# Edge-sort address step of a three-layer graph kernel: semaphore signalling and link counts in the Vector engine's ranking loop

A Trainium2 kernel in raw Bass, reviewed for correctness before it was run.

## The reference

~~~python
import numpy as np
import jax
import jax.numpy as jnp
def _softmax(x, axis=-1):
    return jax.nn.softmax(x, axis=axis)
def _gelu(x):
    return jax.nn.gelu(x, approximate=True)
def _silu(x):
    return jax.nn.silu(x)
def _sigmoid(x):
    return jax.nn.sigmoid(x)
def _layernorm(x, axis=-1, eps=1e-05):
    m = jnp.mean(x, axis=axis, keepdims=True)
    v = jnp.var(x, axis=axis, keepdims=True)
    return (x - m) / jnp.sqrt(v + eps)
def _scatter_add(tgt, idx, src, axis=0):
    return tgt.at[idx].add(src)
def _segment_sum(src, seg, n):
    return jax.ops.segment_sum(src, seg, n)
kernel_name = 'mk_rec_standalone_d1_rec_r8_666160'
def setup_inputs(seed: int=0):
    np.random.seed(seed)
    _w = jnp.asarray
    def _rec_inputs():
        import jax
        import jax.numpy as jnp
        _rk = jax.random.key(seed)
        r_x_ids = jax.random.randint(jax.random.fold_in(_rk, 1), (12500,), 0, 12500, jnp.int32)
        return r_x_ids
    r_x_ids = _rec_inputs()
    def _L0_rec_setup():
        import jax, jax.numpy as jnp
        import numpy as np
        N = 12500
        E = 400000
        D = 128
        NEG_SLOPE = 0.2
        def _spmm(row, col, vals, x):
            msg = vals[:, None] * x[col]
            return jax.ops.segment_sum(msg, row, num_segments=N)
        def _layer(x_prev, row, col, vals, W_a, b_a, W_b, b_b):
            h = _spmm(row, col, vals, x_prev)
            z = (h + x_prev) @ W_a.T + b_a + h * x_prev @ W_b.T + b_b
            return jnp.where(z >= 0, z, NEG_SLOPE * z)
        key = jax.random.key(seed)
        ks = jax.random.split(key, 16)
        x_ids = jnp.arange(N, dtype=jnp.int64) if jax.config.jax_enable_x64 else jnp.arange(N, dtype=jnp.int32)
        row = jax.random.randint(ks[0], (E,), 0, N)
        col = jax.random.randint(ks[1], (E,), 0, N)
        vals = jax.random.uniform(ks[2], (E,), dtype=jnp.float32)
        def xavier(k, shape):
            fan_in, fan_out = (shape[1], shape[0])
            limit = float(np.sqrt(6.0 / (fan_in + fan_out)))
            return jax.random.uniform(k, shape, jnp.float32, -limit, limit)
        emb = xavier(ks[3], (N, D))
        inp = {'x_ids': x_ids, 'row': row, 'col': col, 'vals': vals, 'emb': emb}
        names = ['W1_1', 'W1_2', 'W2_1', 'W2_2', 'W3_1', 'W3_2']
        for i, nm in enumerate(names):
            inp[nm] = xavier(ks[4 + i], (D, D))
            inp['b' + nm[1:]] = jnp.zeros((D,), jnp.float32)
        return inp
    _L0_rec_all = _L0_rec_setup()
    _L0_rec_in = {k: v for k, v in _L0_rec_all.items() if k in ('row', 'col', 'vals', 'emb', 'W1_1', 'b1_1', 'W1_2', 'b1_2', 'W2_1', 'b2_1', 'W2_2', 'b2_2', 'W3_1', 'b3_1', 'W3_2', 'b3_2')}
    del _L0_rec_all
    return {'r_x_ids': r_x_ids, 'L0_rec_row': _L0_rec_in['row'], 'L0_rec_col': _L0_rec_in['col'], 'L0_rec_vals': _L0_rec_in['vals'], 'L0_rec_emb': _L0_rec_in['emb'], 'L0_rec_W1_1': _L0_rec_in['W1_1'], 'L0_rec_b1_1': _L0_rec_in['b1_1'], 'L0_rec_W1_2': _L0_rec_in['W1_2'], 'L0_rec_b1_2': _L0_rec_in['b1_2'], 'L0_rec_W2_1': _L0_rec_in['W2_1'], 'L0_rec_b2_1': _L0_rec_in['b2_1'], 'L0_rec_W2_2': _L0_rec_in['W2_2'], 'L0_rec_b2_2': _L0_rec_in['b2_2'], 'L0_rec_W3_1': _L0_rec_in['W3_1'], 'L0_rec_b3_1': _L0_rec_in['b3_1'], 'L0_rec_W3_2': _L0_rec_in['W3_2'], 'L0_rec_b3_2': _L0_rec_in['b3_2']}
def reference(r_x_ids, L0_rec_row, L0_rec_col, L0_rec_vals, L0_rec_emb, L0_rec_W1_1, L0_rec_b1_1, L0_rec_W1_2, L0_rec_b1_2, L0_rec_W2_1, L0_rec_b2_1, L0_rec_W2_2, L0_rec_b2_2, L0_rec_W3_1, L0_rec_b3_1, L0_rec_W3_2, L0_rec_b3_2):
    import jax
    import jax.numpy as jnp
    def _L0_rec_ref(x_ids, row, col, vals, emb, W1_1, b1_1, W1_2, b1_2, W2_1, b2_1, W2_2, b2_2, W3_1, b3_1, W3_2, b3_2):
        import jax, jax.numpy as jnp
        import numpy as np
        N = 12500
        E = 400000
        D = 128
        NEG_SLOPE = 0.2
        def _spmm(row, col, vals, x):
            msg = vals[:, None] * x[col]
            return jax.ops.segment_sum(msg, row, num_segments=N)
        def _layer(x_prev, row, col, vals, W_a, b_a, W_b, b_b):
            h = _spmm(row, col, vals, x_prev)
            z = (h + x_prev) @ W_a.T + b_a + h * x_prev @ W_b.T + b_b
            return jnp.where(z >= 0, z, NEG_SLOPE * z)
        x = emb[x_ids]
        x1 = _layer(x, row, col, vals, W1_1, b1_1, W1_2, b1_2)
        x2 = _layer(x1, row, col, vals, W2_1, b2_1, W2_2, b2_2)
        x3 = _layer(x2, row, col, vals, W3_1, b3_1, W3_2, b3_2)
        return jnp.concatenate((x, x1, x2, x3), axis=1)
    y = _L0_rec_ref(r_x_ids, L0_rec_row, L0_rec_col, L0_rec_vals, L0_rec_emb, L0_rec_W1_1, L0_rec_b1_1, L0_rec_W1_2, L0_rec_b1_2, L0_rec_W2_1, L0_rec_b2_1, L0_rec_W2_2, L0_rec_b2_2, L0_rec_W3_1, L0_rec_b3_1, L0_rec_W3_2, L0_rec_b3_2)
    return y
_drawn_inputs = setup_inputs
def setup_inputs(seed=0):
    import zlib
    import numpy as np
    out = dict(_drawn_inputs(seed))
    spreads = {'L0_rec_b1_1': (0.0, 0.1),
     'L0_rec_b1_2': (0.0, 0.1),
     'L0_rec_b2_1': (0.0, 0.1),
     'L0_rec_b2_2': (0.0, 0.1),
     'L0_rec_b3_1': (0.0, 2.0),
     'L0_rec_b3_2': (0.0, 2.0)}
    factors = {'L0_rec_W1_2': 64.0}
    for name, (base, spread) in spreads.items():
        noise = np.random.default_rng([zlib.crc32(name.encode()), seed]).standard_normal(out[name].shape)
        drawn = base * np.exp(spread * noise) if base else spread * noise
        out[name] = jnp.asarray(drawn.astype(out[name].dtype))
    for name, factor in factors.items():
        out[name] = (out[name] * factor).astype(out[name].dtype)
    return out
~~~

## The kernel before

This version deadlocked:

~~~text
DeadlockException: Deadlock detected!
simulate(): machine quiescent with 18 timeline(s) still parked — deadlock:
  core 0 I-1510: parked on DeviceAcquire { device: Engine { engine: PE, component: WAIT_STAGE }, role: OTHER, parts: DeviceParts { mask: 65535, mode: 0 } }
  core 0 I-1510: parked on SemWait { wait: SyncWait { sync_type: semaphore, id: 118, ant_name: Some("onehot2_ready"), wait_mode: sem_ge_reg, wait_value: None, wait_reg: Some("PE_tmp_1507") }, receive_overhead_ns: 29 }
  core 0 I-1511: parked on DeviceAcquire { device: Engine { engine: PE, component: WAIT_STAGE }, role: OTHER, parts: DeviceParts { mask: 65535, mode: 0 } }
  core 0 I-1512: parked on DeviceAcquire { device: Engine { engine: PE, component: WAIT_STAGE }, role: OTHER, parts: DeviceParts { mask: 65535, mode: 0 } }
  core 0 I-1514: parked on DeviceAcquire { device: Engine { engine: PE, component: WAIT_STAGE }, role: OTHER, parts: DeviceParts { mask: 65535, mode: 0 } }
  core 0 I-1515: parked on DeviceAcquire { device: Engine { engine: PE, component: WAIT_STAGE }, role: OTHER, parts: DeviceParts { mask: 65535, mode: 0 } }
  core 0 I-1516: parked on DeviceAcquire { device: Engine { engine: PE, component: WAIT_STAGE }, role: OTHER, parts: DeviceParts { mask: 65535, mode: 0 } }
  core 0 I-1518: parked on DeviceAcquire { device: Engine { engine: PE, component: WAIT_STAGE }, role: OTHER, parts: DeviceParts { mask: 65535, mode: 0 } }
[cut]
~~~

~~~python
from contextlib import ExitStack
import concourse.bass as bass
from concourse import mybir
F32 = mybir.dt.float32
BF16 = mybir.dt.bfloat16
I32 = mybir.dt.int32
ALU = mybir.AluOpType
ACT = mybir.ActivationFunctionType
AX = mybir.AxisListType
P = 128
N = 12500
E = 400000
D = 128
LAYERS = 3
SLOPE = 0.2
DMA = 16
BLK = 250
NB = N // BLK
HALF = BLK // 2
COLS = E // P
GRP = 5
RING = 4
STEP = GRP * RING
TILES = -(-(COLS + NB) // STEP) * STEP
STEPS = TILES // STEP
GROUPS = TILES // GRP
LANES = 25
RANKS = COLS // LANES
BANKL = 10
SR = 5
SOUT = RANKS // SR
OHW = LANES * NB
TAB = -(-TILES // P) * P
XG = 4
XGROUPS = N // (HALF * XG)
XR = RING * GRP // XG
XOUT = XGROUPS // XR
ROUND = 12582912.0
def graph_layers(nc, ids, row, col, vals, emb, weights, biases, out):
    ctx = ExitStack()
    with ctx:
        def sb(name, shape, dt=F32):
            return ctx.enter_context(nc.sbuf_tensor(name, shape, dt))
        def sem(name):
            return ctx.enter_context(nc.semaphore(name))
        sorted_edges = nc.dram_tensor("sorted_edges", [P * TILES, 3], F32, kind="Internal").ap()
        tile_offsets = nc.dram_tensor("tile_offsets", [P, TAB // P], I32, kind="Internal").ap()
        hT = sb("hT", [P, N])
        xT = sb("xT", [P, N])
        recs = sb("recs", [P, TILES, 3])
        xg = sb("xg", [P, RING * GRP, D])
        sel = sb("sel", [P, 2 * GRP, BLK])
        oh_tab = sb("oh_tab", [P, TAB])
        ranked = sb("ranked", [P, OHW])
        idx = sb("idx", [P, RING * GRP], I32)
        addr = sb("addr", [P, SR, LANES], I32)
        place = sb("place", [P, 4, LANES])
        stage = sb("stage", [P, SR, LANES, 3])
        w_sb = sb("w_sb", [P, LAYERS, 2, D])
        bias = sb("bias", [1, 3, LAYERS, D])
        iota_w = sb("iota_w", [P, BLK])
        iota_b = sb("iota_b", [P, NB])
        iota_t = sb("iota_t", [P, TAB // P])
        layer_no = sb("layer_no", [P, LAYERS])
        ident = sb("ident", [P, P])
        ones_f = sb("ones_f", [1, P])
        ones_b = sb("ones_b", [P, P], BF16)
        zero_b = sb("zero_b", [P, P], BF16)
        before = sb("before", [P, P], BF16)
        after = sb("after", [P, P], BF16)
        ids_c = sb("ids_c", [N // HALF, HALF], I32)
        ids_f = sb("ids_f", [N // HALF, HALF])
        ids_t = sb("ids_t", [HALF, N // HALF])
        tot_b = sb("tot_b", [P, NB])
        n_tiles = sb("n_tiles", [P, NB])
        end_tile = sb("end_tile", [P, NB])
        tab_f = sb("tab_f", [P, TAB // P])
        tab_i = sb("tab_i", [P, TAB // P], I32)
        ps = ctx.enter_context(nc.psum_tensor("ps", [P, 8, 512], F32))
        flat = recs[:, :, :].rearrange("p t c -> p (t c)")
        raw_row = flat[:, 0:COLS].bitcast(I32)
        raw_col = flat[:, COLS:2 * COLS].bitcast(I32)
        raw_val = flat[:, 2 * COLS:3 * COLS]
        rloc = flat[:, 0:COLS]
        block_of = hT[:, 0:COLS]
        w_raw = hT[:, 4000:4000 + 6 * D].rearrange("p (w d) -> p w d", d=D)
        tot = hT[:, 5000:5000 + OHW].rearrange("p (b l) -> p b l", l=LANES)
        scan_a = hT[:, 6500:6500 + OHW].rearrange("p (b l) -> p b l", l=LANES)
        scan_b = hT[:, 8000:8000 + OHW].rearrange("p (b l) -> p b l", l=LANES)
        base = hT[:, 9500:9500 + OHW].rearrange("p (b l) -> p b l", l=LANES)
        base_l = hT[0:1, 11000:11000 + OHW]
        zeros = sel[:, :, :].rearrange("p s w -> p (s w)")
        ZW = TILES * 3 // 4
        assert ZW <= 2 * GRP * BLK
        oh = oh_tab[:, :].bitcast(BF16)[:, 0:SR * OHW].rearrange("p (r l b) -> p r l b", r=SR, b=NB)
        table = oh_tab[0:1, :].bitcast(I32)
        sumT = [sel[:, 0, :], sel[:, 1, :]]
        prodT = [sel[:, 2, :], sel[:, 3, :]]
        zero_blk = sel[:, 4, :]
        low = [xg[0:HALF, 0:2, :], xg[0:HALF, 2:4, :]]
        x_new = [xg[0:HALF, 4:6, :], xg[0:HALF, 6:8, :]]
        acc = ps[:, 0:3, :]
        part = [ps[:, k % GRP, BLK * (k // GRP):BLK * (k // GRP + 1)] for k in range(2 * GRP)]
        zps = [ps[0:HALF, 5, 0:2 * D].rearrange("p (h d) -> p h d", h=2),
               ps[0:HALF, 6, 0:2 * D].rearrange("p (h d) -> p h d", h=2)]
        tps = [ps[:, 7, 0:BLK], ps[:, 7, 256:256 + BLK]]
        LANE_BANKS = [(0, BANKL), (1, BANKL), (2, LANES - 2 * BANKL)]
        x_rows = out.rearrange("n (l d) -> (n l) d", d=D)
        const_ready = sem("const_ready")
        edges_in = sem("edges_in")
        ids_in = sem("ids_in")
        w_in = sem("w_in")
        zero_filled = sem("zero_filled")
        zeros_ready = sem("zeros_ready")
        dve_link = sem("dve_link")
        rank_link = sem("rank_link")
        counted = sem("counted")
        ids_float = sem("ids_float")
        ids_turned = sem("ids_turned")
        ids_ready = sem("ids_ready")
        w_turned = sem("w_turned")
        w_ready = sem("w_ready")
        rloc_ready = sem("rloc_ready")
        onehot_ready = sem("onehot_ready")
        hist_done = sem("hist_done")
        base_ready = sem("base_ready")
        onehot2_ready = sem("onehot2_ready")
        rank_ready = sem("rank_ready")
        rank_read = sem("rank_read")
        addr_ready = sem("addr_ready")
        stage_ready = sem("stage_ready")
        scattered = [sem(f"scattered{r}") for r in range(SR)]
        tab_ready = sem("tab_ready")
        tab_stored = sem("tab_stored")
        tab_in = sem("tab_in")
        recs_in = sem("recs_in")
        x0_idx = sem("x0_idx")
        x0_got = [sem(f"x0_got{q}") for q in range(XR)]
        x0_turned = sem("x0_turned")
        x0_kept = sem("x0_kept")
        x0_stored = [sem(f"x0_stored{q}") for q in range(XR)]
        idx_ready = sem("idx_ready")
        pool_groups = sem("pool_groups")
        gathered = [sem(f"gathered{g}") for g in range(RING)]
        sel_ready = sem("sel_ready")
        part_ready = sem("part_ready")
        part_added = sem("part_added")
        sum_ready = sem("sum_ready")
        prod_ready = sem("prod_ready")
        blk_zeroed = sem("blk_zeroed")
        zconst_ready = sem("zconst_ready")
        z_ready = sem("z_ready")
        low_ready = sem("low_ready")
        new_ready = sem("new_ready")
        new_turned = sem("new_turned")
        xT_ready = sem("xT_ready")
        stored = [sem(f"stored{q}") for q in range(2)]
        CONSTS = 11
        HISTCREDIT = SR
        READYCREDIT = RING
        ADDCREDIT = 2 * GRP
        block = ctx.enter_context(nc.Block())
        @block.gpsimd
        def _(pool):
            g = nc.gpsimd
            g.memset(ident[:, :], 0.0).then_inc(const_ready, 1)
            g.memset(ones_f[:, :], 1.0).then_inc(const_ready, 1)
            g.memset(ones_b[:, :], 1.0).then_inc(const_ready, 1)
            g.memset(zero_b[:, :], 0.0).then_inc(const_ready, 1)
            pool.wait_ge(const_ready, 4)
            g.affine_select(out=ident[:, :], in_=ident[:, :], compare_op=ALU.not_equal, fill=1.0,
                            base=0, pattern=[[-1, P]], channel_multiplier=1).then_inc(const_ready, 1)
            g.affine_select(out=before[:, :], in_=ones_b[:, :], compare_op=ALU.is_gt, fill=0.0,
                            base=0, pattern=[[1, P]], channel_multiplier=-1).then_inc(const_ready, 1)
            g.affine_select(out=after[:, :], in_=ones_b[:, :], compare_op=ALU.is_ge, fill=0.0,
                            base=0, pattern=[[-1, P]], channel_multiplier=1).then_inc(const_ready, 1)
            g.iota(iota_b[:, :], pattern=[[1, NB]], base=0, channel_multiplier=0,
                   allow_small_or_imprecise_dtypes=True).then_inc(const_ready, 1)
            g.iota(iota_w[:, :], pattern=[[1, BLK]], base=0, channel_multiplier=0,
                   allow_small_or_imprecise_dtypes=True).then_inc(const_ready, 1)
            g.iota(iota_t[:, :], pattern=[[1, TAB // P]], base=0, channel_multiplier=TAB // P,
                   allow_small_or_imprecise_dtypes=True).then_inc(const_ready, 1)
            g.iota(layer_no[:, :], pattern=[[1, LAYERS]], base=0, channel_multiplier=0,
                   allow_small_or_imprecise_dtypes=True).then_inc(const_ready, 1)
            pool.sem_inc(hist_done, HISTCREDIT)
            pool.sem_inc(x0_kept, 1)
            pool.sem_inc(part_ready, READYCREDIT)
            pool.sem_inc(part_added, ADDCREDIT)
            def taken_up():
                pool.sem_inc(pool_groups, 1)
            with pool.Fori(0, XOUT) as j:
                for q in range(XR):
                    pool.wait_ge(x0_idx, j * XR + (q + 1))
                    taken_up()
                    for k in range(q * XG, q * XG + XG):
                        pool.indirect_dma_start(
                            out=xg[0:HALF, k, :], out_offset=None, in_=emb,
                            in_offset=bass.IndirectOffsetOnAxis(ap=idx[0:HALF, k:k + 1], axis=0),
                        ).then_inc(x0_got[q], DMA)
            pool.wait_ge(zero_filled, 4 * DMA)
            with pool.Fori(0, SOUT) as j:
                for r in range(SR):
                    pool.wait_ge(addr_ready, j * SR + (r + 1))
                    pool.wait_ge(stage_ready, j * SR + (r + 1))
                    taken_up()
                    for k in range(LANES):
                        pool.indirect_dma_start(
                            out=sorted_edges,
                            out_offset=bass.IndirectOffsetOnAxis(ap=addr[:, r, k:k + 1], axis=0),
                            in_=stage[:, r, k, :], in_offset=None,
                        ).then_inc(scattered[r], DMA)
            for q in range(XR):
                pool.wait_ge(x0_stored[q], XOUT * DMA)
            with pool.Fori(0, LAYERS) as la:
                with pool.Fori(0, STEPS) as i:
                    for gr in range(RING):
                        pool.wait_ge(idx_ready, la * GROUPS + i * RING + (gr + 1))
                        taken_up()
                        for k in range(gr * GRP, gr * GRP + GRP):
                            pool.indirect_dma_start(
                                out=xg[:, k, :], out_offset=None, in_=x_rows,
                                in_offset=bass.IndirectOffsetOnAxis(ap=idx[:, k:k + 1], axis=0),
                            ).then_inc(gathered[gr], DMA)
                pool.wait_ge(part_added, ADDCREDIT + la * TILES + TILES)
                pool.wait_ge(part_ready, READYCREDIT + la * GROUPS + GROUPS)
                def dense_pair(j, first):
                    for q in range(2):
                        if not first:
                            pool.wait_ge(z_ready, la * NB + j * 2 + (q - 1))
                        blk = bass.ds(j * (2 * BLK) + q * BLK, BLK)
                        g.tensor_tensor(prodT[q], hT[:, blk], xT[:, blk], ALU.mult).then_inc(prod_ready, 1)
                dense_pair(0, True)
                with pool.Fori(1, NB // 2) as j:
                    dense_pair(j, False)
                for q in range(2):
                    pool.wait_ge(stored[q], la * (NB // 2 * DMA) + NB // 2 * DMA)
        @block.sync
        def _(sp):
            for k, src in enumerate((row, col, vals)):
                dst = (raw_row, raw_col, raw_val)[k]
                sp.dma_start(dst, src.rearrange("(p c) -> p c", p=P)).then_inc(edges_in, DMA)
            sp.dma_start(ids_c[:, :], ids.rearrange("(c r) -> c r", r=HALF)).then_inc(ids_in, DMA)
            for k, w in enumerate(weights):
                sp.dma_start(w_raw[:, k, :], w).then_inc(w_in, DMA)
            for k, b in enumerate(biases):
                sp.dma_start(bias[0:1, 1 + k % 2, k // 2, :], b.rearrange("(a d) -> a d", a=1)).then_inc(w_in, DMA)
            sp.wait_ge(zeros_ready, 1)
            fill = sorted_edges.rearrange("(p t) c -> p (t c)", p=P)
            for k in range(4):
                sp.dma_start(fill[:, k * ZW:(k + 1) * ZW], zeros[:, 0:ZW]).then_inc(zero_filled, DMA)
            x0_out = out.rearrange("(n k r) f -> n r k f", k=XG, r=HALF)
            with sp.Fori(0, XOUT) as j:
                for q in range(XR):
                    sp.wait_ge(x0_got[q], j * (XG * DMA) + XG * DMA)
                    sp.dma_start(x0_out[bass.ds(j * XR + q, 1), :, :, 0:D].rearrange("a r k f -> (a r) k f"),
                                 xg[0:HALF, q * XG:q * XG + XG, :]).then_inc(x0_stored[q], DMA)
            sp.wait_ge(tab_ready, 1)
            sp.dma_start(tile_offsets, tab_i[:, :]).then_inc(tab_stored, DMA)
            sp.wait_ge(tab_stored, DMA)
            for r in range(SR):
                sp.wait_ge(scattered[r], SOUT * LANES * DMA)
            sp.dma_start(recs[:, :, :], sorted_edges.rearrange("(p t) c -> p t c", p=P)).then_inc(recs_in, DMA)
            sp.wait_ge(counted, RANKS)
            sp.dma_start(table, tile_offsets.rearrange("p t -> (p t)").rearrange("(a t) -> a t", a=1)).then_inc(tab_in, DMA)
            new_out = out.rearrange("(n h r) (l d) -> n l r h d", h=2, r=HALF, d=D)
            with sp.Fori(0, LAYERS) as la:
                with sp.Fori(0, NB // 2) as j:
                    for q in range(2):
                        sp.wait_ge(new_ready, la * NB + j * 2 + (q + 1))
                        sp.dma_start(
                            new_out[bass.ds(j * 2 + q, 1), bass.ds(la + 1, 1), :, :, :].rearrange("a b r h d -> (a b r) h d"),
                            x_new[q]).then_inc(stored[q], DMA)
            for q in range(2):
                sp.wait_ge(stored[q], LAYERS * (NB // 2) * DMA)
        @block.scalar
        def _(act):
            s = nc.scalar
            act.wait_ge(const_ready, CONSTS)
            act.wait_ge(ids_ready, 1)
            def x0_index(col0, q):
                s.activation(idx[0:HALF, q * XG:q * XG + XG], ids_t[:, col0], ACT.Copy).then_inc(x0_idx, 1)
            def x0_keep(n, count):
                act.wait_ge(x0_turned, count)
                s.activation(xT[:, bass.ds(n * (XG * HALF), XG * HALF)], ps[:, 3, 0:XG * HALF], ACT.Copy).then_inc(x0_kept, 1)
            for n in range(XR - 1):
                x0_index(slice(n * XG, n * XG + XG), n)
            x0_keep(0, 1)
            x0_index(slice((XR - 1) * XG, XR * XG), XR - 1)
            with act.Fori(0, XOUT - 1) as j:
                for q in range(XR):
                    x0_keep(j * XR + (q + 1), j * XR + (q + 2))
                    act.wait_ge(x0_stored[q], j * DMA + DMA)
                    x0_index(bass.ds(j * (XR * XG) + (XR + q) * XG, XG), q)
            for n in range(XGROUPS - XR + 1, XGROUPS):
                x0_keep(n, n + 1)
            act.wait_ge(edges_in, 3 * DMA)
            act.wait_ge(rloc_ready, 1)
            def stage_records(it, r):
                c = bass.ds(it * LANES, LANES)
                s.activation(stage[:, r, :, 0], raw_col[:, c], ACT.Copy)
                s.activation(stage[:, r, :, 1], rloc[:, c], ACT.Copy)
                s.activation(stage[:, r, :, 2], raw_val[:, c], ACT.Copy).then_inc(stage_ready, 1)
            for r in range(SR):
                stage_records(r, r)
            with act.Fori(1, SOUT) as j:
                for r in range(SR):
                    act.wait_ge(scattered[r], j * (LANES * DMA))
                    stage_records(j * SR + r, r)
            act.wait_ge(recs_in, DMA)
            with act.Fori(0, LAYERS) as la:
                with act.Fori(0, STEPS) as i:
                    for gr in range(RING):
                        act.wait_ge(part_ready, la * GROUPS + i * RING + (gr + 1))
                        s.activation(idx[:, gr * GRP:gr * GRP + GRP], recs[:, bass.ds(i * STEP + gr * GRP, GRP), 0],
                                     ACT.Identity, bias=layer_no[:, bass.ds(la, 1)],
                                     scale=float(LAYERS + 1)).then_inc(idx_ready, 1)
                def dense_pair(j, first):
                    n = la * NB + j * 2
                    for q in range(2):
                        act.wait_ge(z_ready, n + (q + 1))
                        if not first:
                            act.wait_ge(new_ready, n + (q - 1))
                        s.activation(low[q], zps[q], ACT.Copy, scale=SLOPE).then_inc(low_ready, 1)
                    if first:
                        act.wait_ge(zconst_ready, la + 1)
                    for q in range(2):
                        blk = bass.ds(j * (2 * BLK) + q * BLK, BLK)
                        s.activation(hT[:, blk], zero_blk, ACT.Copy).then_inc(blk_zeroed, 1)
                    for q in range(2):
                        blk = bass.ds(j * (2 * BLK) + q * BLK, BLK)
                        act.wait_ge(new_turned, n + (q + 1))
                        s.activation(xT[:, blk], tps[q], ACT.Copy).then_inc(xT_ready, 1)
                dense_pair(0, True)
                with act.Fori(1, NB // 2) as j:
                    dense_pair(j, False)
        @block.tensor
        def _(pe):
            t = nc.tensor
            pe.wait_ge(const_ready, CONSTS)
            pe.wait_ge(w_in, 4 * LAYERS * DMA)
            for k in range(2 * LAYERS):
                last = t.transpose(ps[:, 5 + k // 4, (k % 4) * D:(k % 4 + 1) * D], w_raw[:, k, :], ident[:, :])
            last.then_inc(w_turned, 1)
            pe.wait_ge(ids_float, 1)
            t.transpose(ps[0:HALF, 7, 0:N // HALF], ids_f[:, :], ident[0:N // HALF, 0:N // HALF]).then_inc(ids_turned, 1)
            pe.wait_ge(zeros_ready, 1)
            zb = zeros.bitcast(BF16)
            for a, lanes in LANE_BANKS:
                t.matmul(acc[:, a, 0:lanes * NB], zero_b[:, :], zb[:, 0:lanes * NB], start=True, stop=True)
            def hist(it, r):
                pe.wait_ge(onehot_ready, it + 1)
                for a, lanes in LANE_BANKS:
                    last = t.matmul(acc[:, a, 0:lanes * NB], ones_b[:, :],
                                    oh[:, r, a * BANKL:a * BANKL + lanes, :].rearrange("p l b -> p (l b)"),
                                    start=False, stop=True, skip_group_check=True)
                last.then_inc(hist_done, 1)
            with pe.Fori(0, XOUT) as j:
                for q in range(XR):
                    for r in range(SR):
                        hist(j * (XR * SR) + (q * SR + r), r)
                    pe.wait_ge(x0_got[q], j * (XG * DMA) + XG * DMA)
                    pe.wait_ge(x0_kept, j * XR + (q + 1))
                    for k in range(XG):
                        last = t.transpose(ps[:, 3, k * HALF:(k + 1) * HALF], xg[0:HALF, q * XG + k, :], ident[0:HALF, 0:HALF])
                    last.then_inc(x0_turned, 1)
            pe.wait_ge(base_ready, 1)
            for a, lanes in LANE_BANKS:
                t.matmul(acc[:, a, 0:lanes * NB], ones_f[0:1, :],
                         base_l[:, a * BANKL * NB:(a * BANKL + lanes) * NB], start=True, stop=True)
            with pe.Fori(0, SOUT) as j:
                for r in range(SR):
                    pe.wait_ge(onehot2_ready, j * SR + (r + 1))
                    for stage_, lhs in enumerate((before, after)):
                        if stage_:
                            pe.wait_ge(rank_read, j * SR + (r + 1))
                        for a, lanes in LANE_BANKS:
                            last = t.matmul(acc[:, a, 0:lanes * NB], lhs[:, :],
                                            oh[:, r, a * BANKL:a * BANKL + lanes, :].rearrange("p l b -> p (l b)"),
                                            start=False, stop=True, skip_group_check=True)
                        last.then_inc(counted if stage_ else rank_ready, 1)
            pe.wait_ge(w_ready, 1)
            with pe.Fori(0, LAYERS) as la:
                with pe.Fori(0, STEPS) as i:
                    for gr in range(RING):
                        n = la * GROUPS + i * RING
                        pe.wait_ge(gathered[gr], la * (STEPS * GRP * DMA) + i * (GRP * DMA) + GRP * DMA)
                        pe.wait_ge(sel_ready, n + (gr + 1))
                        pe.wait_ge(part_added, la * TILES + i * STEP + (gr + 1) * GRP)
                        for k in range(GRP):
                            last = t.matmul(part[(gr % 2) * GRP + k], xg[:, gr * GRP + k, :],
                                            sel[:, (gr % 2) * GRP + k, :], start=True, stop=True)
                        last.then_inc(part_ready, 1)
                def dense_pair(j, first):
                    n = la * NB + j * 2
                    for q in range(2):
                        pe.wait_ge(sum_ready, n + (q + 1))
                        pe.wait_ge(prod_ready, n + (q + 1))
                        if not first:
                            pe.wait_ge(new_ready, n + (q - 1))
                        for h in range(2):
                            rows = slice(h * HALF, (h + 1) * HALF)
                            t.matmul(zps[q][:, h, :], sumT[q][:, rows], w_sb[:, bass.ds(la, 1), 0, :].rearrange("p a d -> p (a d)"), start=True, stop=False)
                            t.matmul(zps[q][:, h, :], prodT[q][:, rows], w_sb[:, bass.ds(la, 1), 1, :].rearrange("p a d -> p (a d)"), start=False, stop=False)
                            last = t.matmul(zps[q][:, h, :], ones_f[0:1, 0:HALF], bias[0:1, 0, bass.ds(la, 1), :].rearrange("p a d -> p (a d)"),
                                            start=False, stop=True)
                        last.then_inc(z_ready, 1)
                    for q in range(2):
                        pe.wait_ge(new_ready, n + (q + 1))
                        if not first:
                            pe.wait_ge(xT_ready, n + (q - 1))
                        for h in range(2):
                            last = t.transpose(tps[q][:, h * HALF:(h + 1) * HALF], x_new[q][:, h, :], ident[0:HALF, 0:HALF])
                        last.then_inc(new_turned, 1)
                dense_pair(0, True)
                with pe.Fori(1, NB // 2) as j:
                    dense_pair(j, False)
        @block.vector
        def _(dve):
            v = nc.vector
            links = [0]
            def link(ins):
                links[0] += 1
                ins.then_inc(dve_link, 1)
                dve.wait_ge(dve_link, links[0])
            v.memset(zeros, 0.0).then_inc(zeros_ready, 1)
            dve.wait_ge(ids_in, DMA)
            v.tensor_copy(ids_f[:, :], ids_c[:, :]).then_inc(ids_float, 1)
            dve.wait_ge(ids_turned, 1)
            v.tensor_copy(ids_t[:, :], ps[0:HALF, 7, 0:N // HALF]).then_inc(ids_ready, 1)
            dve.wait_ge(edges_in, 3 * DMA)
            link(v.tensor_scalar(block_of, raw_row, -(BLK - 1) / 2, 1.0 / BLK, ALU.add, ALU.mult))
            link(v.tensor_scalar(block_of, block_of, ROUND, -ROUND, ALU.add, ALU.add))
            v.scalar_tensor_tensor(rloc, block_of, -float(BLK), raw_row, ALU.mult, ALU.add).then_inc(rloc_ready, 1)
            dve.wait_ge(const_ready, CONSTS)
            def one_hot(it, r):
                return v.tensor_tensor(oh[:, r, :, :],
                                       block_of[:, bass.ds(it * LANES, LANES)][:, :, None].to_broadcast([P, LANES, NB]),
                                       iota_b[:, None, :].to_broadcast([P, LANES, NB]), ALU.is_equal)
            with dve.Fori(0, SOUT) as j:
                for r in range(SR):
                    dve.wait_ge(hist_done, j * SR + (r + 1))
                    one_hot(j * SR + r, r).then_inc(onehot_ready, 1)
            dve.wait_ge(w_turned, 1)
            wf = w_sb[:, :, :, :].rearrange("p l k d -> p (l k d)")
            v.tensor_copy(wf[:, 0:4 * D], ps[:, 5, 0:4 * D])
            v.tensor_copy(wf[:, 4 * D:6 * D], ps[:, 6, 0:2 * D])
            v.tensor_tensor(bias[0:1, 0, :, :], bias[0:1, 1, :, :], bias[0:1, 2, :, :], ALU.add).then_inc(w_ready, 1)
            dve.wait_ge(hist_done, RANKS + SR)
            v.tensor_copy(tot[:, :, 0:2 * BANKL].rearrange("p b (a l) -> p a l b", a=2),
                          acc[:, 0:2, 0:BANKL * NB].rearrange("p a (l b) -> p a l b", b=NB))
            link(v.tensor_copy(tot[:, :, 2 * BANKL:LANES].rearrange("p b l -> p l b"),
                               acc[:, 2, 0:(LANES - 2 * BANKL) * NB].rearrange("p (l b) -> p l b", b=NB)))
            link(v.tensor_reduce(tot_b[:, :], tot, AX.X, ALU.add))
            link(v.tensor_scalar(n_tiles[:, :], tot_b[:, :], (P - 1) / 2, 1.0 / P, ALU.add, ALU.mult))
            link(v.tensor_scalar(n_tiles[:, :], n_tiles[:, :], ROUND, -ROUND, ALU.add, ALU.add))
            link(v.memset(tot_b[:, :], 1.0))
            link(v.tensor_tensor_scan(end_tile[:, :], tot_b[:, :], n_tiles[:, :], 0.0, ALU.mult, ALU.add))
            link(v.memset(scan_a, 1.0))
            v.memset(scan_a[:, :, 0:1], 0.0)
            v.tensor_copy(scan_b[:, :, 1:LANES], tot[:, :, 0:LANES - 1])
            link(v.tensor_tensor(tot_b[:, :], end_tile[:, :], n_tiles[:, :], ALU.subtract))
            link(v.tensor_scalar(scan_b[:, :, 0], tot_b[:, :], float(P), None, ALU.mult))
            link(v.tensor_tensor_scan(base.rearrange("p b l -> p (b l)"), scan_a.rearrange("p b l -> p (b l)"),
                                      scan_b.rearrange("p b l -> p (b l)"), 0.0, ALU.mult, ALU.add))
            v.tensor_copy(base_l.rearrange("p (l b) -> p b l", b=NB), base[0:1, :, :]).then_inc(base_ready, 1)
            big = ranked[:, :].rearrange("p (t b) -> p t b", b=NB)
            link(v.tensor_tensor(big, iota_t[:, :, None].to_broadcast([P, TAB // P, NB]),
                                 end_tile[:, None, :].to_broadcast([P, TAB // P, NB]), ALU.is_ge))
            link(v.tensor_reduce(tab_f[:, :], big, AX.X, ALU.add))
            v.tensor_scalar(tab_i[:, :], tab_f[:, :], float(NB - 1), float(BLK), ALU.min, ALU.mult).then_inc(tab_ready, 1)
            step_links = [0]
            def rank_step(it, r, j, first):
                def chain(ins):
                    step_links[0] += 1
                    ins.then_inc(rank_link, 1)
                    dve.wait_ge(rank_link, it * 5 + step_links[0])
                step_links[0] = 0
                dve.wait_ge(rank_ready, it + 1)
                v.tensor_tensor(ranked[:, 0:2 * BANKL * NB].rearrange("p (a x) -> p a x", a=2), acc[:, 0:2, 0:BANKL * NB],
                                oh[:, r, 0:2 * BANKL, :].rearrange("p (a l) b -> p a (l b)", a=2), ALU.mult)
                v.tensor_tensor(ranked[:, 2 * BANKL * NB:OHW], acc[:, 2, 0:(LANES - 2 * BANKL) * NB],
                                oh[:, r, 2 * BANKL:LANES, :].rearrange("p l b -> p (l b)"), ALU.mult).then_inc(rank_read, 1)
                dve.wait_ge(rank_read, it + 1)
                chain(v.tensor_reduce(place[:, 0, :], ranked[:, :].rearrange("p (l b) -> p l b", b=NB), AX.X, ALU.add))
                chain(v.tensor_scalar(place[:, 1, :], place[:, 0, :], -(P - 1) / 2, 1.0 / P, ALU.add, ALU.mult))
                chain(v.tensor_scalar(place[:, 2, :], place[:, 1, :], ROUND, -ROUND, ALU.add, ALU.add))
                chain(v.scalar_tensor_tensor(place[:, 3, :], place[:, 2, :], -float(P), place[:, 0, :], ALU.mult, ALU.add))
                if not first:
                    dve.wait_ge(scattered[r], j * (LANES * DMA))
                chain(v.scalar_tensor_tensor(addr[:, r, :], place[:, 3, :], float(TILES), place[:, 2, :], ALU.mult, ALU.add))
                return None
            def rank_round(j, first):
                for r in range(SR):
                    one_hot(j * SR + r, r).then_inc(onehot2_ready, 1)
                    rank_step(j * SR + r, r, j, first)
            rank_round(0, True)
            with dve.Fori(1, SOUT) as j:
                rank_round(j, False)
            link(v.memset(hT[:, :], 0.0))
            dve.wait_ge(recs_in, DMA)
            dve.wait_ge(tab_in, DMA)
            with dve.Fori(0, LAYERS) as la:
                def select(t0, gr, k):
                    slot = (gr % 2) * GRP + k
                    at = bass.ds(t0 + (gr * GRP + k), 1)
                    return v.tensor_scalar(sel[:, slot, :], iota_w[:, :], recs[:, at, 1], recs[:, at, 2],
                                           ALU.is_equal, ALU.mult)
                def step(t0, i, last_step):
                    for gr in range(RING):
                        _, offs = nc.values_load_multi_w_load_instructions(
                            table[0:1, bass.ds(t0 + gr * GRP, GRP)], engines=[mybir.EngineType.DVE],
                            min_val=0, max_val=N - BLK, skip_runtime_bounds_check_because="the table holds offsets of blocks")
                        dve.wait_ge(part_ready, la * GROUPS + i * RING + (READYCREDIT + gr + 1))
                        for k in range(GRP):
                            dve.wait_ge(part_added, la * TILES + i * STEP + (ADDCREDIT + gr * GRP + k))
                            blk = hT[:, bass.ds(offs[k], BLK)]
                            v.tensor_tensor(blk, blk, part[(gr % 2) * GRP + k], ALU.add).then_inc(part_added, 1)
                            if not (last_step and gr == RING - 1):
                                built = select(t0, gr + 1, k)
                                if k == GRP - 1:
                                    built.then_inc(sel_ready, 1)
                for k in range(GRP):
                    built = select(0, 0, k)
                built.then_inc(sel_ready, 1)
                with dve.Fori(0, STEPS - 1) as i:
                    step(i * STEP, i, False)
                step((STEPS - 1) * STEP, STEPS - 1, True)
                dve.wait_ge(part_added, la * TILES + (ADDCREDIT + TILES))
                v.memset(zero_blk, 0.0).then_inc(zconst_ready, 1)
                def dense_pair(j, first):
                    n = la * NB + j * 2
                    for q in range(2):
                        blk = bass.ds(j * (2 * BLK) + q * BLK, BLK)
                        if not first:
                            dve.wait_ge(z_ready, n + (q - 1))
                        v.tensor_tensor(sumT[q], hT[:, blk], xT[:, blk], ALU.add).then_inc(sum_ready, 1)
                    for q in range(2):
                        dve.wait_ge(low_ready, n + (q + 1))
                        if not first:
                            dve.wait_ge(new_turned, n + (q - 1))
                            dve.wait_ge(stored[q], la * (NB // 2 * DMA) + j * DMA)
                        v.tensor_tensor(x_new[q], zps[q], low[q], ALU.max).then_inc(new_ready, 1)
                dense_pair(0, True)
                with dve.Fori(1, NB // 2) as j:
                    dense_pair(j, False)
                dve.wait_ge(blk_zeroed, la * NB + NB)
_INS = ["r_x_ids", "L0_rec_row", "L0_rec_col", "L0_rec_vals", "L0_rec_emb"]
_LAYERS = [("L0_rec_W%d_%d" % (la, k), "L0_rec_b%d_%d" % (la, k)) for la in (1, 2, 3) for k in (1, 2)]
def kernel(**inputs):
    import numpy as np
    import concourse.bacc as bacc
    from concourse.bass_utils import run_bass_kernel_spmd
    nc = bacc.Bacc("TRN2", target_bir_lowering=False, num_devices=1)
    arrays, aps = {}, {}
    for name in _INS + [n for pair in _LAYERS for n in pair]:
        a = np.ascontiguousarray(inputs[name])
        arrays["in_" + name] = a
        aps[name] = nc.dram_tensor("in_" + name, a.shape, mybir.dt.from_np(a.dtype), kind="ExternalInput").ap()
    out = nc.dram_tensor("out_x", (N, D * (LAYERS + 1)), F32, kind="ExternalOutput").ap()
    graph_layers(nc, *[aps[n] for n in _INS], [aps[w] for w, _ in _LAYERS], [aps[b] for _, b in _LAYERS], out)
    r = run_bass_kernel_spmd(nc, [arrays], core_ids=[0])
    return r.results[0]["out_x"]
~~~

## The change

The kernel sorts 400000 edges into 250-row destination blocks by counting on the PE. It scatters the records to DRAM, then runs three gather, one-hot matmul and dense layers. The change makes the last Vector instruction of each ranking step, which forms the scatter address, signal `addr_ready` so that Pool can start that step's 25 scatters. The private `rank_link` chain now links only the four instructions before it, so its wait values advance by four per step.

~~~diff
--- before.py
+++ after.py
@@ -472,9 +472,9 @@
             def rank_step(it, r, j, first):
                 def chain(ins):
                     step_links[0] += 1
                     ins.then_inc(rank_link, 1)
-                    dve.wait_ge(rank_link, it * 5 + step_links[0])
+                    dve.wait_ge(rank_link, it * 4 + step_links[0])
                 step_links[0] = 0
                 dve.wait_ge(rank_ready, it + 1)
                 v.tensor_tensor(ranked[:, 0:2 * BANKL * NB].rearrange("p (a x) -> p a x", a=2), acc[:, 0:2, 0:BANKL * NB],
                                 oh[:, r, 0:2 * BANKL, :].rearrange("p (a l) b -> p a (l b)", a=2), ALU.mult)
@@ -486,10 +486,10 @@
                 chain(v.tensor_scalar(place[:, 2, :], place[:, 1, :], ROUND, -ROUND, ALU.add, ALU.add))
                 chain(v.scalar_tensor_tensor(place[:, 3, :], place[:, 2, :], -float(P), place[:, 0, :], ALU.mult, ALU.add))
                 if not first:
                     dve.wait_ge(scattered[r], j * (LANES * DMA))
-                chain(v.scalar_tensor_tensor(addr[:, r, :], place[:, 3, :], float(TILES), place[:, 2, :], ALU.mult, ALU.add))
-                return None
+                v.scalar_tensor_tensor(addr[:, r, :], place[:, 3, :], float(TILES), place[:, 2, :],
+                                       ALU.mult, ALU.add).then_inc(addr_ready, 1)
             def rank_round(j, first):
                 for r in range(SR):
                     one_hot(j * SR + r, r).then_inc(onehot2_ready, 1)
                     rank_step(j * SR + r, r, j, first)
~~~

## The check

The check is the build for the chip, then a run in the instruction-level simulator with its race detector on. The run must end, and the outputs must be finite and agree with the reference within bounds. The ways it can end:

A. it passes
B. a data race: two accesses to the same memory (SBUF, PSUM or DRAM) that nothing orders, a PSUM bank conflict among them
C. a semaphore race: a wait that different increments can meet, or an increment or clear that is not ordered with a wait and can change what the wait sees
D. deadlock or hang: instructions wait on each other for ever, whether the build finds the cycle, the simulator stops, or the run times out
E. NaN or inf turns up in an output or on the way
F. wrong values: finite, but they differ from the reference by more than the check allows
G. a read of memory that was never written or still holds another tile's data, or an access out of bounds
H. the build refuses the kernel: no space, an operand or instruction that the hardware rules do not allow, or a check of the builder such as low-precision accumulation
I. the chip stops the program with an error

## The review, before the run

**Changed counts.** `chain` now runs four times per step: the reduce, `place` 1, `place` 2 and `place` 3. The wait `it * 4 + step_links[0]` therefore matches exactly over all 125 steps. `addr_ready` gains 1 per step, and Pool waits for `j * SR + (r + 1)`, at most 125. The previous version never raised it, which explains the deadlock.

**Address step.** `addr` reads `place` 2 and 3, both already waited for. It is no longer waited for itself, and the next step rewrites `place` 2. That write comes after waits on later Vector instructions of the same in-order queue. The kernel relies on the same in-order completion for the first `ranked` multiply and for the three stage copies.

**Scatter ring.** `addr` and `stage` slot r are rewritten only after `scattered[r]` reaches j*400, which is 25 DMAs of 16. Round j cannot issue before that, so increments do not mix. The zero fill is 4*2385 = 9540 = 3180*3 words per partition, and `zero_filled` is waited for first. Ranks are unique, because `before` plus `after` sum to all ones. The largest address is below 407040, exact in fp32.

**Aliases.**
- `recs` overwrites the raw edges only after every scatter, hence after every stage copy.
- `table` overwrites `oh` after `counted` reaches 125. That follows the Vector reads through `rank_read`.
- `hT` is cleared after `base_l`, `w_raw` and `block_of` have been read.

**Gather loop.** The credit of 4 on `part_ready` lets ACT refill `idx` for group n once group n-4 is consumed. That also protects `xg` and keeps `gathered[gr]` unambiguous at 80 per group. `sel_ready` gains 1+635 = 636 per layer, as the PE expects. The add wait is 10 plus all earlier adds, so read-modify-writes on `hT` are ordered.

**Banks 0 to 4.** Consecutive groups use two halves of the same banks, so PE writes could meet Vector reads. They do not. `sel_ready` for group g+1 comes from a select issued after the last add of group g, and the next adds wait for `part_ready`. The engines alternate.

**Dense phase.**
- `prodT` and `sumT` reuse waits for `z_ready` n+q-1.
- `zps` and `low` reuse waits for `new_ready` n+q-1.
- `x_new` waits for `new_turned` and for `stored[q]` at la*400+16j.
- ACT clears `hT` after both `z_ready` increments.
- Across layers Pool waits for `stored`, and Vector waits for `blk_zeroed`.

No cycle appears among these waits.

**Least trusted place.** `tps = [ps[:, 7, 0:BLK], ps[:, 7, 256:256+BLK]]` puts both transpose outputs in bank 7. After `new_turned` n+1, ACT copies `tps[0]`. Apart from the previous pair's `xT_ready`, the PE waits only for `new_ready` n+2 before writing `tps[1]`. That increment depends on ACT's second `low`, which precedes the copy in ACT's queue, so nothing orders the two accesses.

In steady state the two `x_new` results come about 0.4 µs apart. The transposes and the copy each take a few hundred ns, so they probably overlap in time. The columns are disjoint, so no bytes conflict. The Trainium skill's PSUM page counts a PE write beside a ScalarE read in one bank and quadrant as a collision even at disjoint columns. A bank-granular check would stop here with B, while an address-granular check sees nothing. Elsewhere bank use is serial or separate: `zps` has banks 5 and 6, and bank 3 is guarded by `x0_kept`.

A smaller doubt is whether unordered scatters into `sorted_edges` are judged by their actual rows, which are distinct.

**Numerics and initialisation.** Counts and rounding are exact, and the data path is fp32. Padding records are zero with valid row indices. `xT`, `recs` and `table` are fully written before they are read. `max(z, 0.2z)` is the right activation.

The byte-level ordering closes everywhere, and the missing signal is restored. The bank 7 pair is the one suspicion left open.

A 0.52, B 0.35, C 0.02, D 0.03, E 0.01, F 0.03, G 0.02, H 0.01, I 0.01

Forecast: A

## The result

The version failed with a data race.

~~~text
PsumBankConflict: PSUM bank conflict (core 0): PE WRITE(ps) and the earlier Activation READ(ps) both use PSUM bank 7, partitions 0-31, and nothing orders them: the earlier instruction is Activation instruction #1066 and engine PE is only synchronized with Activation instructions through #1063. Two engines may not access one 2048-byte PSUM bank within the same 32-partition quadrant at the same time, reads included and whether or not their bytes overlap (here partitions 0-127 on Activation and 0-127 on PE): the bank is one single-ported RAM per partition and the hardware does not arbitrate. On trn2 the NEFF runs to completion and NRT reports TRAINIUM_NC_ERROR_TYPE_PSUM_COLLISION (NRT_EXEC_COMPLETED_WITH_ERR, code 1004), a colliding read can return corrupted data and a colliding Activation or DVE write is mostly dropped; measured for every pairing of a PE write, an Activation read or write and a DVE read or write in one block, clean across quadrants and across banks. Order the two with a semaphore wait, or put them on different banks. (neuron-cc's scheduler fences such pairs, in a pass concourse does not run; Tile serializes the accesses to each PSUM bank.)
Prior Instruction I-1215 : ACT Activation wait:S[new_turned]>=R[Activation_tmp_1201] out=[dt.float32@xT_set:[[12500, 128], [1, 250]]] in=[dt.float32@ps_set+3584:[[4096, 128], [1, 250]], 0, 1, 0] func=ActivationFunctionType.Copy  update:S[xT_ready]++1
Current Instruction I-1674 :  PE Matmult wait:S[new_ready]>=R[PE_tmp_1660] out=[dt.float32@ps_set+3840:[[4096, 128], [1, 125]]] in=[dt.float32@ident_set:[[128, 125], [1, 125]], dt.float32@xg_set+768:[[2560, 125], [1, 128]]] start_tensor_calc=True stop_tensor_calc=True is_transpose=True tile_size=(128, 128) tile_position=(0, 0) 
~~~

## The repair

A later version passed the same check. Against the failing version:

~~~diff
--- before.py
+++ after.py
@@ -44,6 +44,7 @@
         def sem(name):
             return ctx.enter_context(nc.semaphore(name))
         sorted_edges = nc.dram_tensor("sorted_edges", [P * TILES, 3], F32, kind="Internal").ap()
+        x_now = nc.dram_tensor("x_now", [N, D], F32, kind="Internal").ap()
         tile_offsets = nc.dram_tensor("tile_offsets", [P, TAB // P], I32, kind="Internal").ap()
         hT = sb("hT", [P, N])
         xT = sb("xT", [P, N])
@@ -61,7 +62,6 @@
         iota_w = sb("iota_w", [P, BLK])
         iota_b = sb("iota_b", [P, NB])
         iota_t = sb("iota_t", [P, TAB // P])
-        layer_no = sb("layer_no", [P, LAYERS])
         ident = sb("ident", [P, P])
         ones_f = sb("ones_f", [1, P])
         ones_b = sb("ones_b", [P, P], BF16)
@@ -100,12 +100,10 @@
         low = [xg[0:HALF, 0:2, :], xg[0:HALF, 2:4, :]]
         x_new = [xg[0:HALF, 4:6, :], xg[0:HALF, 6:8, :]]
         acc = ps[:, 0:3, :]
-        part = [ps[:, k % GRP, BLK * (k // GRP):BLK * (k // GRP + 1)] for k in range(2 * GRP)]
-        zps = [ps[0:HALF, 5, 0:2 * D].rearrange("p (h d) -> p h d", h=2),
-               ps[0:HALF, 6, 0:2 * D].rearrange("p (h d) -> p h d", h=2)]
-        tps = [ps[:, 7, 0:BLK], ps[:, 7, 256:256 + BLK]]
+        part = [ps[:, 3 * g + k // 2, BLK * (k % 2):BLK * (k % 2 + 1)] for g in range(2) for k in range(GRP)]
+        zps = [ps[0:HALF, q, 0:2 * D].rearrange("p (h d) -> p h d", h=2) for q in range(2)]
+        tps = [ps[:, 2 + q, 0:BLK] for q in range(2)]
         LANE_BANKS = [(0, BANKL), (1, BANKL), (2, LANES - 2 * BANKL)]
-        x_rows = out.rearrange("n (l d) -> (n l) d", d=D)
         const_ready = sem("const_ready")
         edges_in = sem("edges_in")
         ids_in = sem("ids_in")
@@ -155,7 +153,7 @@
         new_turned = sem("new_turned")
         xT_ready = sem("xT_ready")
         stored = [sem(f"stored{q}") for q in range(2)]
-        CONSTS = 11
+        CONSTS = 10
         HISTCREDIT = SR
         READYCREDIT = RING
         ADDCREDIT = 2 * GRP
@@ -179,8 +177,6 @@
             g.iota(iota_w[:, :], pattern=[[1, BLK]], base=0, channel_multiplier=0,
                    allow_small_or_imprecise_dtypes=True).then_inc(const_ready, 1)
             g.iota(iota_t[:, :], pattern=[[1, TAB // P]], base=0, channel_multiplier=TAB // P,
-                   allow_small_or_imprecise_dtypes=True).then_inc(const_ready, 1)
-            g.iota(layer_no[:, :], pattern=[[1, LAYERS]], base=0, channel_multiplier=0,
                    allow_small_or_imprecise_dtypes=True).then_inc(const_ready, 1)
             pool.sem_inc(hist_done, HISTCREDIT)
             pool.sem_inc(x0_kept, 1)
@@ -210,7 +206,7 @@
                             in_=stage[:, r, k, :], in_offset=None,
                         ).then_inc(scattered[r], DMA)
             for q in range(XR):
-                pool.wait_ge(x0_stored[q], XOUT * DMA)
+                pool.wait_ge(x0_stored[q], XOUT * 2 * DMA)
             with pool.Fori(0, LAYERS) as la:
                 with pool.Fori(0, STEPS) as i:
                     for gr in range(RING):
@@ -218,7 +214,7 @@
                         taken_up()
                         for k in range(gr * GRP, gr * GRP + GRP):
                             pool.indirect_dma_start(
-                                out=xg[:, k, :], out_offset=None, in_=x_rows,
+                                out=xg[:, k, :], out_offset=None, in_=x_now,
                                 in_offset=bass.IndirectOffsetOnAxis(ap=idx[:, k:k + 1], axis=0),
                             ).then_inc(gathered[gr], DMA)
                 pool.wait_ge(part_added, ADDCREDIT + la * TILES + TILES)
@@ -233,7 +229,7 @@
                 with pool.Fori(1, NB // 2) as j:
                     dense_pair(j, False)
                 for q in range(2):
-                    pool.wait_ge(stored[q], la * (NB // 2 * DMA) + NB // 2 * DMA)
+                    pool.wait_ge(stored[q], la * (NB * DMA) + NB * DMA)
         @block.sync
         def _(sp):
             for k, src in enumerate((row, col, vals)):
@@ -249,10 +245,13 @@
             for k in range(4):
                 sp.dma_start(fill[:, k * ZW:(k + 1) * ZW], zeros[:, 0:ZW]).then_inc(zero_filled, DMA)
             x0_out = out.rearrange("(n k r) f -> n r k f", k=XG, r=HALF)
+            x0_now = x_now.rearrange("(n k r) f -> n r k f", k=XG, r=HALF)
             with sp.Fori(0, XOUT) as j:
                 for q in range(XR):
                     sp.wait_ge(x0_got[q], j * (XG * DMA) + XG * DMA)
                     sp.dma_start(x0_out[bass.ds(j * XR + q, 1), :, :, 0:D].rearrange("a r k f -> (a r) k f"),
+                                 xg[0:HALF, q * XG:q * XG + XG, :]).then_inc(x0_stored[q], DMA)
+                    sp.dma_start(x0_now[bass.ds(j * XR + q, 1), :, :, :].rearrange("a r k f -> (a r) k f"),
                                  xg[0:HALF, q * XG:q * XG + XG, :]).then_inc(x0_stored[q], DMA)
             sp.wait_ge(tab_ready, 1)
             sp.dma_start(tile_offsets, tab_i[:, :]).then_inc(tab_stored, DMA)
@@ -263,6 +262,7 @@
             sp.wait_ge(counted, RANKS)
             sp.dma_start(table, tile_offsets.rearrange("p t -> (p t)").rearrange("(a t) -> a t", a=1)).then_inc(tab_in, DMA)
             new_out = out.rearrange("(n h r) (l d) -> n l r h d", h=2, r=HALF, d=D)
+            new_now = x_now.rearrange("(n h r) d -> n r h d", h=2, r=HALF)
             with sp.Fori(0, LAYERS) as la:
                 with sp.Fori(0, NB // 2) as j:
                     for q in range(2):
@@ -270,8 +270,10 @@
                         sp.dma_start(
                             new_out[bass.ds(j * 2 + q, 1), bass.ds(la + 1, 1), :, :, :].rearrange("a b r h d -> (a b r) h d"),
                             x_new[q]).then_inc(stored[q], DMA)
+                        sp.dma_start(new_now[bass.ds(j * 2 + q, 1), :, :, :].rearrange("a r h d -> (a r) h d"),
+                                     x_new[q]).then_inc(stored[q], DMA)
             for q in range(2):
-                sp.wait_ge(stored[q], LAYERS * (NB // 2) * DMA)
+                sp.wait_ge(stored[q], LAYERS * (NB // 2) * 2 * DMA)
         @block.scalar
         def _(act):
             s = nc.scalar
@@ -289,7 +291,7 @@
             with act.Fori(0, XOUT - 1) as j:
                 for q in range(XR):
                     x0_keep(j * XR + (q + 1), j * XR + (q + 2))
-                    act.wait_ge(x0_stored[q], j * DMA + DMA)
+                    act.wait_ge(x0_stored[q], j * (2 * DMA) + 2 * DMA)
                     x0_index(bass.ds(j * (XR * XG) + (XR + q) * XG, XG), q)
             for n in range(XGROUPS - XR + 1, XGROUPS):
                 x0_keep(n, n + 1)
@@ -312,8 +314,7 @@
                     for gr in range(RING):
                         act.wait_ge(part_ready, la * GROUPS + i * RING + (gr + 1))
                         s.activation(idx[:, gr * GRP:gr * GRP + GRP], recs[:, bass.ds(i * STEP + gr * GRP, GRP), 0],
-                                     ACT.Identity, bias=layer_no[:, bass.ds(la, 1)],
-                                     scale=float(LAYERS + 1)).then_inc(idx_ready, 1)
+                                     ACT.Copy).then_inc(idx_ready, 1)
                 def dense_pair(j, first):
                     n = la * NB + j * 2
                     for q in range(2):
@@ -538,7 +539,7 @@
                         dve.wait_ge(low_ready, n + (q + 1))
                         if not first:
                             dve.wait_ge(new_turned, n + (q - 1))
-                            dve.wait_ge(stored[q], la * (NB // 2 * DMA) + j * DMA)
+                            dve.wait_ge(stored[q], la * (NB * DMA) + j * (2 * DMA))
                         v.tensor_tensor(x_new[q], zps[q], low[q], ALU.max).then_inc(new_ready, 1)
                 dense_pair(0, True)
                 with dve.Fori(1, NB // 2) as j:
~~~

## Which parts matter

Each of these was run through the same check:

- only the part of the repair at lines 292 to 541 (from `act.wait_ge(x0_stored[q], j * DMA + DMA)`) of the failing version: deadlocked ("DeadlockException: Deadlock detected! / simulate(): machine quiescent with 13 timeline(s) still parked — deadlock: /   core 0 I-1438: parked on DeviceAcquire { device: Engine { engine: PE, component: WAIT_STAGE }, role: OTHER, parts: DeviceParts { mask: 65535, mode: 0 } }")
- the repair without its part at lines 236 to 256 (from `pool.wait_ge(stored[q], la * (NB // 2 * DMA) + NB // 2 * DMA)`) of the failing version: deadlocked ("DeadlockException: Deadlock detected! / simulate(): machine quiescent with 13 timeline(s) still parked — deadlock: /   core 0 I-1447: parked on DeviceAcquire { device: Engine { engine: PE, component: WAIT_STAGE }, role: OTHER, parts: DeviceParts { mask: 65535, mode: 0 } }")
- the repair without its part at lines 266 to 274 (from `with sp.Fori(0, LAYERS) as la:`) of the failing version: deadlocked ("DeadlockException: Deadlock detected! / simulate(): machine quiescent with 6 timeline(s) still parked — deadlock: /   core 0 I-1275: parked on SemWait { wait: SyncWait { sync_type: semaphore, id: 161, ant_name: Some("new_turned"), wait_mode: sem_ge_reg, wait_value: None, wait_reg: Some("Activation_tmp_1247") }, receive_overhead_ns: 4 }")

## Why

**The fault.** Both transpose outputs of a dense pair sit in one PSUM bank: `tps = [ps[:, 7, 0:BLK], ps[:, 7, 256:256 + BLK]]`. The bank is 512 fp32 wide. The message's read at `ps_set+3584` is 7*512, so it is `tps[0]`. The write at `ps_set+3840` is 256 columns further, so it is `tps[1]`. The PE's input at `xg_set+768` is slot 6 of `xg`, the first half of `x_new[1]`.

**Order of events.**
- ACT's code order in a pair is two `low` copies, two clears of `hT`, then the two `xT` copies out of `tps`.
- The copy from `tps[0]` waits for `new_turned`.
- In the first pair the PE's second transpose group waits only for `pe.wait_ge(new_ready, n + (q + 1))`. In later pairs it also waits for `xT_ready` at n, which covers the previous pair's copies and not this pair's.
- `new_ready` comes from Vector, which waited `dve.wait_ge(low_ready, n + (q + 1))`. At q=1 the PE therefore knows that ACT's second `low` is done, and nothing later.

**The count.**
- ACT executes 25 + 25 activations for x0 and 125*3 = 375 stage copies, which is 425.
- It then forms 636 index groups in layer 0, reaching 1061.
- The two `low` copies are #1062 and #1063, the clears #1064 and #1065, and the copy from `tps[0]` #1066.
- These are the message's numbers: PE is synchronized "through #1063" and the read is "#1066". The conflict is in the first pair of the first layer.

The edited lines did not create this. They added the missing `addr_ready` increment, and the run then got as far as the dense phase.

**What removes it.** The line `tps = [ps[:, 2 + q, 0:BLK] for q in range(2)]` puts the outputs in banks 2 and 3. It adds no wait. The two engines may still overlap in time, but no longer in one bank, so this is a cure. Across pairs, `tps[0]` is rewritten after `new_ready` n+1. That follows a `low` which ACT issues after the previous pair's `xT` copies.

**What does not bear on it.**
- The new `part` layout: the failing run finished layer 0's gather phase on the old layout with no report.
- Moving `zps` to banks 0 and 1: it already had one bank per q.
- `x_now`, the dropped `layer_no`, and the doubled counts on `x0_stored` and `stored`. Nothing shown says why these were wanted.

**The runs of parts.** All three deadlock because doubled waits were separated from the doubled stores.
- With only lines 292 to 541, ACT waits before `x0_index` for `x0_stored[0]` to reach 32, with one DMA giving 16. SP's next store that raises `x0_stored[0]` waits for a gather, which Pool holds until that `x0_index`.
- Without lines 236 to 256, the same counts apply.
- Without lines 266 to 274, Vector in the second pair waits for `stored[q]` at 32 with 16 given. This wait stands before its `new_ready`. The PE waits for that `new_ready` before transposing, and ACT waits for `new_turned`, as printed.

These causes are read from the counts. The last run still helps: the first pair has no `stored` wait, so the run must have passed it, and no bank conflict was reported there. The `tps` line was in place in that run.

**Smallest repair (not run).** In the PE's transpose loop, for q=1, add a wait for `xT_ready` at n+1. ACT's copy waits for `new_turned` n+1, and the ACT instructions before it in the pair wait for `z_ready` up to n+2, `zconst_ready` and `new_ready` up to n. All of these are raised before the PE reaches the added wait, so no cycle forms. Moving only `tps[1]` to one of banks 0 to 4, which the dense phase does not use, should also serve by the same reading; not run. Banks 5 and 6 would not do, because the next pair's `zps` writes do not wait for the `xT` copies.

**Not settled.** No run applied the `tps` line alone, or the repair without it.

## On a chip

It can do harm on a chip: the Trainium skill's PSUM page reports that a TensorE write against a ScalarE read in one bank and quadrant raises `PSUM_COLLISION` (status 1004) even at disjoint columns, and that colliding reads mostly return wrong data. Here the wrong data would go into `xT` and so into the next layer. It needs the copy and the transpose to overlap in time, which no run on a chip shows.

## The review in hindsight

The review found the cause and chose another letter. It named both halves of bank 7, quoted the `tps` line, followed `new_ready` back to ACT's second `low`, and concluded "nothing orders the two accesses". That is the tool's message.

The step that went wrong is "A bank-granular check would stop here with B, while an address-granular check sees nothing", resolved toward "The byte-level ordering closes everywhere". It assumed without support that the race detector might compare bytes. The description of the check counts a PSUM bank conflict among data races, and the PSUM page the review itself cited makes the bank and quadrant the unit. With no ordering line to quote, the suspicion was not closed, so passing could not be the conclusion.

The estimate of "about 0.4 µs" was beside the point, because the report rests on synchronisation and not on measured overlap. Counting ACT's instructions would have placed the conflict in the very first pair, three instructions after the last one the PE was known to follow.

The clearing of banks 0 to 4 is consistent with the run, which completed layer 0's gather phase without a report.

## What to carry to other kernels

When two PSUM buffers of a ping-pong share one 2 KiB bank and a 32-partition quadrant, treat them as one buffer between engines: disjoint columns do not help, so give each its own bank or add a wait. For each access to a bank, find the last instruction of the other engine that a wait proves finished. Check that every access of that engine to the same bank and quadrant, read or write, is either not issued after it or itself ordered after the access in hand. After a deadlock is cured, review the phases that the earlier run never reached with the same care as the edited lines.
